# A change to a kernel

A Trainium2 kernel in raw Bass. Each change is traced through the code before it is run; then its result is given, and at the end why.

## The inputs

The reference program's inputs, by name, type and shape:

~~~text
x: float32 [4096, 256]
adj: float32 [4096, 4096]
L0_gnn_W: float32 [4, 64, 64]
L0_gnn_V: float32 [4, 2, 64, 1]
L0_gnn_enc_bn_gamma: float32 [256]
L0_gnn_enc_bn_beta: float32 [256]
L0_gnn_enc_mlp_W: float32 [256, 256]
L0_gnn_enc_mlp_b: float32 [256]
L0_gnn_enc_mlp_bn_gamma: float32 [256]
L0_gnn_enc_mlp_bn_beta: float32 [256]
L0_gnn_dec_mlp_W: float32 [256, 256]
L0_gnn_dec_mlp_b: float32 [256]
L0_gnn_dec_mlp_bn_gamma: float32 [256]
L0_gnn_dec_mlp_bn_beta: float32 [256]
~~~

## The kernel

This version passes the check below. Parts that the changes do not touch are left out, as marked.

~~~python
from contextlib import ExitStack
import concourse.bass as bass
from concourse import mybir
ALU = mybir.AluOpType
ACT = mybir.ActivationFunctionType
F32 = mybir.dt.float32
F16 = mybir.dt.float16
F8 = mybir.dt.float8e4
ds = bass.ds
P = 128
N = 4096
F = 256
H = 4
D = F // H
NT = N // P
NB = F // P
HP = 2
CH = 2048
NCH = N // CH
BK = 512
NC = N // BK
PASSES = NCH * NB
RING = 4
ITS = NT // RING
# ... lines 25 to 28 left out
LO_SCALE = 2048.0
GI = 512
NG = N // GI
GT = GI // P
def build(nc, xT, x, adjT, W, WT, V, enc_g, enc_b, encm_WT, encm_bias, encm_g, encm_b,
          decm_WT, decm_bias, decm_g, decm_b, out):
    adj8 = nc.dram_tensor("adj8", [N, N // 4], F32, kind="Internal").ap()
    f1_d = nc.dram_tensor("f1_d", [H, N], F32, kind="Internal").ap()
    den_d = nc.dram_tensor("den_d", [H, N], F32, kind="Internal").ap()
    rec_d = nc.dram_tensor("rec_d", [H, N], F32, kind="Internal").ap()
    with ExitStack() as ctx:
        def sb(name, shape, dt=F32):
            return ctx.enter_context(nc.sbuf_tensor(name, shape, dt))
        def sem(name):
            return ctx.enter_context(nc.semaphore(name))
        vals = sb("vals", [P, NT, F])
        agg = sb("agg", [P, NB, N])
        ering = sb("ering", [P, RING, HP * CH])
        f1b = sb("f1b", [P, 2, HP, CH])
        io = sb("io", [P, 8192])
        vx = sb("vx", [P, RING, HP, D + 1])
        wm = sb("wm", [P, NB, P + 2 * H])
        wtbd = sb("wtbd", [P, NB, P])
        vbd = sb("vbd", [P, NB, 2 * H])
        wenc = sb("wenc", [P, NB, F])
        wdec = sb("wdec", [P, NB, F])
        cols = sb("cols", [P, NB, 8])
        f2h = sb("f2h", [P, NT, H])
        dsm = sb("dsm", [P, 32])
        rsm = sb("rsm", [P, 32])
        ident = sb("ident", [P, P])
        ones16 = sb("ones16", [P, 2], F16)
# ... lines 61 to 67 stand in the diff
        degs = sb("degs", [P, GT, 8])
        ps = ctx.enter_context(nc.psum_tensor("ps", [P, 8, BK], F32))
        mask_w = io[:, 0:RING * CH // 4].rearrange("p (s n) -> p s n", s=RING)
        mask = io[:, 0:RING * CH // 4].bitcast(F8).rearrange("p (s n) -> p s n", s=RING)
        stage = io[:, 2048:6144].rearrange("p (s n) -> p s n", s=2)
# ... lines 73 to 105 stand in the diff
            return sum(first_visit(q) for q in range(p))
        def reload(p):
            return p - visit(p)
        def chunk(p):
            return (p % PASSES) // NB
        def pair(p):
            return p % NB
        def tile_of(it, u):
            return it * RING + u
        def evacuations(p):
            return 4 * (p + 1) if p < PASSES else 4 * PASSES + 2 * (p + 1 - PASSES)
        def very_first(p, it):
            return p == 0 and isinstance(it, int) and it == 0
        def held(eng):
            eng.sem_inc(s["held"], 1)
# ... lines 121 to 147 stand in the diff
                for u in range(RING):
                    n = tile_of(it, u)
                    k = visit(p) * NT + n
# ... lines 151 to 167 left out
            def spread_den(p):
                sp.wait_ge(s["evacuated"], evacuations(p))
                for h in range(HP):
                    sp.dma_start(den_d[pair(p) * HP + h:pair(p) * HP + h + 1, chunk(p) * CH:(chunk(p) + 1) * CH],
                                 rden[D * h:D * h + 1, :]).then_inc(s["den_stored"], 16)
                sp.wait_ge(s["den_stored"], 32 * (p + 1))
                for h in range(HP):
                    src = den_d[pair(p) * HP + h, chunk(p) * CH:(chunk(p) + 1) * CH]
                    sp.dma_start(dsm[D * h:D * h + D, :], src.rearrange("(q c) -> q c", c=32))\
                        .then_inc(s["den_in"], 16)
            def spread_rec(p):
                sp.wait_ge(s["rec_made"], 2 * (p + 1))
                for h in range(HP):
                    dst = rec_d[pair(p) * HP + h, chunk(p) * CH:(chunk(p) + 1) * CH]
                    sp.dma_start(dst.rearrange("(q c) -> q c", c=32), rsm[D * h:D * h + D, :])\
                        .then_inc(s["rec_stored"], 16)
                sp.wait_ge(s["rec_stored"], 32 * (p + 1))
                load_rec(p)
# ... lines 186 to 189 left out
            for p in range(2 * PASSES):
                tiles = bring_adj if first_visit(p) else load_masks
                if p == 1:
                    for k in range(RING):
                        sp.wait_ge(adj_stored[k], 16 * ITS)
                if p == NB + 1:
# ... lines 196 to 203 stand in the diff
                tiles(p, 1)
                if 1 <= p < PASSES:
                    spread_rec(p - 1)
                if 1 <= p and p + 1 < 2 * PASSES:
                    sp.wait_ge(s["tanh_done"], NT * p)
# ... lines 209 to 217 stand in the diff
            sp.dma_start(xn, x.rearrange("(t p) f -> p t f", p=P)).then_inc(s["xn_in"], 16)
            sp.wait_ge(s["agg_done"], 2 * PASSES)
            adj_v = adj8.rearrange("(t p) n -> p t n", p=P)
            def load_group(g, slot):
                sp.dma_start(adjg_w[:, slot, :, :], adj_v[:, :, ds(g * (GI // 4), GI // 4)]).then_inc(adjg_in[slot], 16)
# ... lines 223 to 229 stand in the diff
                for v in range(2):
                    sp.wait_ge(s["u_full"], GT * (2 * gg + v + 1))
                    load_group(2 * gg + v + 2, v)
                    store_group(2 * gg + v)
# ... lines 234 to 240 stand in the diff
            pool.memset(wtbd[:, :, :], 0.0).then_inc(s["zeroed"], 1)
            pool.memset(vbd[:, :, :], 0.0).then_inc(s["zeroed"], 1)
            pool.memset(ident[:, :], 0.0).then_inc(s["ident_set"], 1)
            pool.wait_ge(s["ident_set"], 1)
            pool.affine_select(out=ident[:, :], in_=ident[:, :], compare_op=ALU.not_equal, fill=1.0,
                               base=0, pattern=[[-1, P]], channel_multiplier=1).then_inc(s["ident_set"], 1)
# ... lines 247 to 249 left out
            pool.memset(eps[:, 1:2], EPS_LN).then_inc(s["ones_set"], 1)
            pool.wait_ge(s["ones_set"], 4)
            def steps(p, it):
# ... lines 253 to 267 stand in the diff
                                     vals[:, ds(n, 1), pair(p) * P:(pair(p) + 1) * P]
                                     .rearrange("p a (h d) -> p (a h) d", h=HP)).then_inc(s["vx_ready"], 1)
            for p in range(2 * PASSES):
# ... lines 271 to 277 stand in the diff
        @block.scalar
        def _(act):
            def tanh(p, it, u):
                n = tile_of(it, u)
# ... lines 282 to 287 stand in the diff
                                          bias=f2h[:, ds(n, 1), k],
                                          scale=0.5)
                last.then_inc(s["tanh_done"], 1)
            def exp(p, n, slot):
                act.wait_ge(s["tanh_done"], NT * p + n + 1)
                act.activation(ering[:, slot, :], ering[:, slot, :], ACT.Exp, scale=0.5)\
                    .then_inc(s["e_ready"], 1)
            def steps(p, it):
                for u in range(RING):
# ... lines 297 to 349 stand in the diff
                    act.activation(utmp[:, k, :], ps[:, k, F:2 * F], ACT.Copy, scale=1.0 / LO_SCALE)\
                        .then_inc(s["lo_scaled"], 1)
                    act.activation(degs[:, k, 0:1], ps[:, 4 + k, 0:1], ACT.Sqrt).then_inc(s["deg_sqrt"], 1)
                    act.wait_ge(s["y_step"], 3 * (GT * g + k) + 3)
                    act.activation(degs[:, k, 7:8], lnmv[:, k, 1:2], ACT.Sqrt, bias=eps[:, 1:2])\
                        .then_inc(s["y_sqrt"], 1)
        @block.vector
        def _(dve):
# ... lines 358 to 368 stand in the diff
                    bank = ps[:, 4 + u, 0:NB * (P + 2 * H)].rearrange("p (b c) -> p b c", b=NB)
                    dve.wait_ge(s["xw_full"], n + 1)
                    dve.tensor_copy(vals[:, ds(n, 1), :].rearrange("p a (b c) -> p (a b) c", b=NB), bank[:, :, 0:P])
                    for b in range(NB):
                        last = dve.tensor_scalar(f2h[:, ds(n, 1), b * HP:(b + 1) * HP],
# ... lines 374 to 387 stand in the diff
                        .then_inc(s["p_ready"], 1)
            def evacuate(p):
                dve.wait_ge(s["e_used"], NT * (p + 1))
                for h in range(HP):
                    rows = slice(D * h, D * h + D)
# ... lines 393 to 398 left out
            def reciprocals(p):
                dve.wait_ge(s["den_in"], 32 * (p + 1))
                dve.tensor_scalar(dsm[:, :], dsm[:, :], TINY, None, ALU.max).then_inc(s["rec_made"], 1)
                dve.wait_ge(s["rec_made"], 2 * p + 1)
                dve.reciprocal(rsm[:, :], dsm[:, :]).then_inc(s["rec_made"], 1)
            def normalise(p):
# ... lines 405 to 417 stand in the diff
                ins.then_inc(s["bn_step"], 1)
                dve.wait_ge(s["bn_step"], step[0])
            def bn_coefficients(k, gamma, beta):
                for b in range(NB):
                    last = dve.bn_aggr(mv[:, b, :], stats[:, b, :, :].rearrange("p c s -> p (c s)"))
# ... lines 423 to 481 stand in the diff
                masks(p, 2)
                if 1 <= p and p != PASSES:
                    normalise(p - 1)
                with dve.Fori(3, ITS) as it:
# ... lines 486 to 526 stand in the diff
                    r = GT * g + k
                    d = degs[:, k, :]
# ... lines 529 to 532 left out
                    dve.tensor_copy(d[:, 1:2], ps[:, 4 + k, 0:1]).then_inc(s["u_free"], 1)
                    dve.tensor_scalar(d[:, 2:3], d[:, 0:1], EPS_NORM, None, ALU.max).then_inc(s["deg_step"], 1)
# ... lines 535 to 537 left out
                    dve.tensor_scalar(d[:, 4:5], d[:, 3:4], 1.0, None, ALU.add).then_inc(s["deg_step"], 1)
                    dve.wait_ge(s["deg_step"], 7 * r + 4)
                    dve.wait_ge(s["u_free"], GT + r + 1)
                    dve.tensor_tensor(d[:, 5:6], d[:, 4:5], d[:, 1:2], ALU.mult).then_inc(s["deg_step"], 1)
# ... lines 542 to 544 left out
                    dve.tensor_tensor(d[:, 6:7], d[:, 6:7], d[:, 4:5], ALU.mult).then_inc(s["deg_step"], 1)
# ... lines 546 to 552 left out
                    held(dve)
                    dve.bn_aggr(lnmv[:, k, :], lnst[:, k, :]).then_inc(s["y_step"], 1)
# ... lines 555 to 561 stand in the diff
        def _(pe):
            pe.wait_ge(s["w_in"], 16 * 4 * H)
            for b in range(NB):
                last = pe.matmul(ps[:, 0, b * 2 * H:(b + 1) * 2 * H], wtbd[:, b, :], vbd[:, b, :],
# ... lines 566 to 586 stand in the diff
                for u in range(RING):
                    n = tile_of(it, u)
# ... lines 589 to 593 left out
                    for h in range(HP):
# ... lines 595 to 597 left out
                        for c in range(4):
                            last = pe.matmul(ps[0:D + 1, 4 * h + c, :], vx[:, u, h, :],
# ... lines 600 to 655 stand in the diff
                    pe.wait_ge(adjg_in[v], 16 * (gg + 1))
                    for k in range(GT):
# ... lines 658 to 663 stand in the diff
                        last.then_inc(s["u_full"], 1)
def kernel(x, adj, L0_gnn_W, L0_gnn_V, L0_gnn_enc_bn_gamma, L0_gnn_enc_bn_beta, L0_gnn_enc_mlp_W,
# ... lines 666 to 670 left out
    x, adj, W = np.asarray(x), np.asarray(adj), np.asarray(L0_gnn_W)
# ... lines 672 to 689 left out
~~~

## The check

Each version is built for the chip and then run in the instruction-level simulator with its race detector on. The run must end, and the outputs must be finite and agree with the reference within bounds. A version can fail by a data race, a semaphore race, a deadlock, NaN or inf, wrong values, a read of memory that it has not written, or a refusal by the build. The simulator fills memory that was never written with NaN and refuses most reads of bytes that still belong to an earlier tile. The race detector takes semaphore waits and drains, with what follows from them, as order. Queue order serves between TensorE's matmuls and transposes, except in the row-tile case below; on another engine it does not order a compute instruction's write after an earlier compute instruction's read, whatever the distance. It also counts as data races, when nothing orders them, two engines on one PSUM bank and 32-partition quadrant, reads included; two matmuls from different row tiles of one tiling mode into one bank and quadrant; and two Pool instructions in which different Q7 cores both read or both write the same 16 partitions, the cores being counted from each operand's start partition. A wait on an engine's compute instruction covers its earlier compute instructions. Most reads of SBUF or PSUM bytes last written under another tensor's name are refused, padding included.

## Change 1, to the kernel above

~~~diff
--- before.py
+++ after.py
@@ -61,7 +61,7 @@
         eps = sb("eps", [P, 2])
         stats = sb("stats", [P, NB, NC, 6])
         mv = sb("mv", [P, NB, 2])
-        bnc = sb("bnc", [P, NB, 4])
+        bnc = sb("bnc", [P, 3, NB, 4])
         lnst = sb("lnst", [P, NT, 6])
         lnmv = sb("lnmv", [P, NT, 2])
         lnsd = sb("lnsd", [P, NT, 2])
@@ -73,33 +73,33 @@
         rden = io[:, 6144:8192]
         adjg_w = io[:, :].rearrange("p (s t n) -> p s t n", s=2, t=NT)
         adjg = io[:, :].bitcast(F8).rearrange("p (s t n) -> p s t n", s=2, t=NT)
-        xTs = ering[:, 0:2, :]
+        xTs = ering[:, 2:4, :]
         f1row = agg[0:H, 0, :]
-        h_enc = ering[:, 0:2, :]
-        tmp_enc = ering[:, 2:4, :].rearrange("p a (k n) -> p a k n", n=BK)
+        tmp_enc = io[:, 2048:6144].rearrange("p (a k n) -> p a k n", a=2, n=BK)
+        tmp_dec = f1b[:, :, :, :].rearrange("p a h (k n) -> p a (h k) n", n=BK)
         yc = ering[:, 0:2, :]
         xn = ering[:, 2:4, :].rearrange("p a (t f) -> p (a t) f", f=F)
-        tmp_dec = f1b[:, :, :, :].rearrange("p a h (k n) -> p a (h k) n", n=BK)
         x1s = ering[:, 0:2, :].bitcast(F16).rearrange("p a (t c) -> p (a t) c", c=2 * F)
         dtmp = f1b[:, 0, :, :].rearrange("p h (k f) -> p (h k) f", f=F)
         utmp = f1b[:, 1, :, :].rearrange("p h (k f) -> p (h k) f", f=F)
         ybuf = agg[:, 0, :].rearrange("p (k f) -> p k f", f=F)
         s = {k: sem(k) for k in (
-            "zeroed", "w_in", "x_in", "mlp_in", "cols_in", "ident_set", "ones_set",
+            "zeroed", "w_in", "mlp_in", "cols_in", "ident_set", "ones_set",
             "wv_done", "wv_copied", "xw_full", "xw_free", "f1_full", "f1_copied", "f1_stored",
             "tanh_done", "e_ready", "p_ready", "e_used", "vx_ready", "mask_conv",
-            "evacuated", "stats_done", "den_stored", "den_in", "rec_made", "rec_stored", "rden_in", "agg_done",
-            "bn_mv", "bn_sd", "bn_step", "xn_ready", "z_full", "e_made", "z_free",
-            "elu_step", "emb_ready", "tr_full", "tr_copied", "yc_full", "yc_exp", "yc_done",
-            "xn_in", "ln_step", "ln_sd", "x1_done", "hi_made", "d_made", "lo_made",
-            "u_full", "u_free", "lo_scaled", "deg_step", "deg_sqrt", "y_step", "y_sqrt", "y_ready",
-            "fin_step", "held")}
+            "evacuated", "den_stored", "den_in", "rec_made", "rec_stored", "rden_in", "agg_done",
+            "stats_done", "scaled", "bn_mv", "bn_sd", "bn_step", "xn_ready", "z_full", "z_free", "elu_step", "y_step0",
+            "h_ready", "y_full", "y_free", "yc_ready", "tr_full", "tr_copied", "emb_ready",
+            "xn_in", "sum_ready", "ln_aggr", "ln_sd", "ln_rec", "x1_done", "hi_made",
+            "d_made", "lo_made", "u_full", "u_free", "lo_scaled", "deg_step", "deg_sqrt", "y_step",
+            "y_sqrt", "y_ready", "fin_step", "held")}
+        x_in = [sem(f"x_in{k}") for k in range(4)]
         f1_in = [sem(f"f1_in{b}") for b in range(2)]
         mask_in = [sem(f"mask_in{k}") for k in range(RING)]
         stage_in = [sem(f"stage_in{k}") for k in range(2)]
         adj_stored = [sem(f"adj_stored{k}") for k in range(RING)]
         adjg_in = [sem(f"adjg_in{k}") for k in range(2)]
-        y_free = [sem(f"y_free{k}") for k in range(GT)]
+        out_free = [sem(f"out_free{k}") for k in range(GT)]
         def first_visit(p):
             return p in (0, NB)
         def visit(p):
@@ -121,27 +121,31 @@
         block = ctx.enter_context(nc.Block())
         @block.sync
         def _(sp):
-            for b in range(NB):
-                sp.dma_start(xTs[:, b, :], xT[b * P:(b + 1) * P, :]).then_inc(s["x_in"], 16)
             sp.wait_ge(s["zeroed"], 3)
             with nc.allow_non_contiguous_dma(reason="single columns of the small V"):
                 for h in range(H):
                     rows, b, c = slice(D * (h % 2), D * (h % 2) + D), h // 2, D * (h % 2)
-                    sp.dma_start(wm[rows, b, c:c + D], W[h]).then_inc(s["w_in"], 16)
                     sp.dma_start(wtbd[rows, b, c:c + D], WT[h]).then_inc(s["w_in"], 16)
                     sp.dma_start(vbd[rows, b, h:h + 1], V[h, 0]).then_inc(s["w_in"], 16)
                     sp.dma_start(vbd[rows, b, H + h:H + h + 1], V[h, 1]).then_inc(s["w_in"], 16)
+                    sp.dma_start(wm[rows, b, c:c + D], W[h]).then_inc(s["w_in"], 16)
+                for k in range(4):
+                    c = slice(k * N // 4, (k + 1) * N // 4)
+                    sp.dma_start(xTs[:, :, c], xT.rearrange("(b p) n -> p b n", p=P)[:, :, c]).then_inc(x_in[k], 16)
                 for k, v in enumerate((enc_g, enc_b, encm_bias, encm_g, encm_b, decm_bias, decm_g, decm_b)):
                     sp.dma_start(cols[:, :, k], v.rearrange("(b p) -> p b", p=P)).then_inc(s["cols_in"], 16)
             sp.dma_start(wenc[:, :, :], encm_WT.rearrange("(b p) o -> p b o", p=P)).then_inc(s["mlp_in"], 16)
             sp.dma_start(wdec[:, :, :], decm_WT.rearrange("(b p) o -> p b o", p=P)).then_inc(s["mlp_in"], 16)
-            sp.wait_ge(s["f1_copied"], NC)
-            sp.dma_start(f1_d, f1row).then_inc(s["f1_stored"], 16)
-            sp.wait_ge(s["f1_stored"], 16)
+            def store_f1(c):
+                sp.wait_ge(s["f1_copied"], (c + 1) * NC // NCH)
+                sp.dma_start(f1_d[:, c * CH:(c + 1) * CH], f1row[:, c * CH:(c + 1) * CH])\
+                    .then_inc(s["f1_stored"], 16)
+                sp.wait_ge(s["f1_stored"], 16 * (c + 1))
             def load_f1(p):
                 for h in range(HP):
                     src = f1_d[pair(p) * HP + h:pair(p) * HP + h + 1, chunk(p) * CH:(chunk(p) + 1) * CH]
                     sp.dma_start(f1b[:, p % 2, h, :], src.to_broadcast([P, CH])).then_inc(f1_in[p % 2], 16)
+            store_f1(0)
             load_f1(0)
             load_f1(1)
             def bring_adj(p, it):
@@ -196,8 +200,12 @@
                     for k in range(RING):
                         sp.wait_ge(adj_stored[k], 32 * ITS)
                 tiles(p, 0)
-                if 1 <= p < PASSES:
+                if p == 0:
+                    store_f1(1)
+                if 1 <= p <= PASSES:
                     spread_den(p - 1)
+                if p == PASSES:
+                    spread_rec(p - 1)
                 if p > PASSES:
                     sp.wait_ge(s["agg_done"], p - 1)
                     load_rec(p - 1)
@@ -209,9 +217,6 @@
                     load_f1(p + 1)
                 with sp.Fori(2, ITS) as it:
                     tiles(p, it)
-                if p == PASSES - 1:
-                    spread_den(p)
-                    spread_rec(p)
             sp.wait_ge(s["agg_done"], 2 * PASSES - 1)
             load_rec(2 * PASSES - 1)
             sp.wait_ge(s["e_used"], 2 * PASSES * NT)
@@ -223,7 +228,7 @@
             def store_group(g):
                 for k in range(GT):
                     sp.wait_ge(s["y_ready"], GT * g + k + 1)
-                    sp.dma_start(out[ds(g * GI + k * P, P), :], ybuf[:, k, :]).then_inc(y_free[k], 16)
+                    sp.dma_start(out[ds(g * GI + k * P, P), :], ybuf[:, k, :]).then_inc(out_free[k], 16)
             load_group(0, 0)
             load_group(1, 1)
             with sp.Fori(0, NG // 2 - 1) as gg:
@@ -234,7 +239,7 @@
             for g in range(NG - 2, NG):
                 store_group(g)
             for k in range(GT):
-                sp.wait_ge(y_free[k], 16 * NG + 16)
+                sp.wait_ge(out_free[k], 16 * NG + 16)
         @block.gpsimd
         def _(pool):
             pool.memset(wm[:, :, :], 0.0).then_inc(s["zeroed"], 1)
@@ -253,15 +258,6 @@
                 for u in range(RING):
                     n = tile_of(it, u)
                     m = NT * p + n
-                    if first_visit(p):
-                        k = visit(p) * NT + n
-                        pool.wait_ge(stage_in[u % 2], 16 * (visit(p) * NT // 2 + it * 2 + u // 2 + 1))
-                        if not very_first(p, it):
-                            pool.wait_ge(s["p_ready"], m - RING + 1)
-                            pool.wait_ge(adj_stored[u], 16 * (visit(p) * ITS + it))
-                        held(pool)
-                        pool.tensor_copy(mask[:, u, :], stage[:, u % 2, :], saturate=False)\
-                            .then_inc(s["mask_conv"], 1)
                     if not very_first(p, it):
                         pool.wait_ge(s["e_used"], m - RING + 1)
                     pool.tensor_copy(vx[:, u, :, 0:D],
@@ -271,7 +267,7 @@
                 if p == 0:
                     pool.wait_ge(s["xw_free"], NT)
                 if p == PASSES:
-                    pool.wait_ge(s["tr_copied"], NT)
+                    pool.wait_ge(s["tr_copied"], NT // 2)
                 steps(p, 0)
                 with pool.Fori(1, ITS) as it:
                     steps(p, it)
@@ -282,6 +278,10 @@
                 m = NT * p + n
                 if not very_first(p, it):
                     act.wait_ge(s["e_used"], m - RING + 1)
+                elif u < 2:
+                    act.wait_ge(s["xw_free"], n + 1)
+                else:
+                    act.wait_ge(s["xw_free"], NT)
                 for h in range(HP):
                     k = pair(p) * HP + h
                     last = act.activation(ering[:, u, h * CH:(h + 1) * CH], f1b[:, p % 2, h, :], ACT.Tanh,
@@ -297,53 +297,103 @@
                     tanh(p, it, u)
                     if not (very_first(p % PASSES, it) and u == 0):
                         exp(p, tile_of(it, u) - 1, (u - 1) % RING)
-            def elu_exp(tmp, bias, base, full, done):
-                with act.Fori(0, NC // 2) as i:
-                    for v in range(4):
-                        act.wait_ge(s[full], base + 4 * i + v + 1)
-                        act.activation(tmp[:, 0, v, :], ps[:, v, :], ACT.Exp,
-                                       bias=cols[:, v % 2, bias:bias + 1] if bias is not None else 0.0)\
-                            .then_inc(s[done], 1)
+            def elu_parts(k, v, full, free, room, bank, tmp, slot, bias):
+                act.wait_ge(s[full], k + 1)
+                if not (isinstance(k, int) and k < 4):
+                    act.wait_ge(s[room], k - 3)
+                b = cols[:, v % 2, bias:bias + 1] if bias is not None else 0.0
+                act.activation(tmp[:, 0, slot + v, :], ps[:, bank + v, :], ACT.Exp, bias=b)
+                act.activation(tmp[:, 1, slot + v, :], ps[:, bank + v, :], ACT.Relu, bias=b).then_inc(s[free], 1)
             def bn_sqrt(k):
                 act.wait_ge(s["bn_mv"], k + 1)
-                act.activation(bnc[:, :, 0], mv[:, :, 1], ACT.Sqrt, bias=eps[:, 0:1]).then_inc(s["bn_sd"], 1)
-            def copy_transposed(base):
-                with act.Fori(0, ITS) as it:
-                    for u in range(RING):
-                        act.wait_ge(s["tr_full"], base + it * RING + u + 1)
-                        act.activation(vals[:, ds(it * RING + u, 1), :], ps[:, u:u + 1, 0:F], ACT.Copy)\
-                            .then_inc(s["tr_copied"], 1)
-            act.wait_ge(s["xw_free"], NT)
+                act.activation(bnc[:, k, :, 0], mv[:, :, 1], ACT.Sqrt, bias=eps[:, 0:1]).then_inc(s["bn_sd"], 1)
+            def encoder():
+                def copy_transposed(c, v):
+                    for q in range(2):
+                        act.wait_ge(s["tr_full"], 2 * c + q + 1)
+                        act.activation(vals[:, ds(4 * c + 2 * q, 2), :].rearrange("p a f -> p (a f)"),
+                                       ps[:, 4 + 2 * v + q, :], ACT.Copy).then_inc(s["tr_copied"], 1)
+                def piece(c, v):
+                    for o in range(NB):
+                        elu_parts(2 * c + o, 2 * v + o, "z_full", "z_free", "h_ready", 0, tmp_enc, 0, 2)
+                for c in range(2):
+                    piece(c, c)
+                with act.Fori(1, NC // 2) as i:
+                    for v in range(2):
+                        piece(2 * i + v, v)
+                        copy_transposed(2 * i + v - 2, v)
+                for c in range(NC - 2, NC):
+                    copy_transposed(c, c % 2)
+            def decoder():
+                def y_piece(c, v):
+                    for o in range(NB):
+                        elu_parts(2 * c + o, 2 * v + o, "y_full", "y_free", "yc_ready", 4, tmp_dec, 4, None)
+                def z_piece(c, v):
+                    for o in range(NB):
+                        elu_parts(2 * NC + 2 * c + o, 2 * v + o, "z_full", "z_free", "h_ready", 0, tmp_dec, 0, 5)
+                y_piece(0, 0)
+                for c in range(2):
+                    y_piece(c + 1, (c + 1) % 2)
+                    z_piece(c, c)
+                with act.Fori(1, NC // 2 - 1) as i:
+                    for v in range(2):
+                        y_piece(2 * i + v + 1, (v + 1) % 2)
+                        z_piece(2 * i + v, v)
+                y_piece(NC - 1, 1)
+                z_piece(NC - 2, 0)
+                z_piece(NC - 1, 1)
+            def affine_out(c):
+                for b in range(NB):
+                    a = agg[:, b, c * BK:(c + 1) * BK]
+                    act.activation(a, a, ACT.Identity, scale=bnc[:, 2, b, 1:2], bias=bnc[:, 2, b, 3:4])\
+                        .then_inc(s["emb_ready"], 1)
+            def ln_sqrt(g):
+                act.wait_ge(s["ln_aggr"], 8 * (g + 1))
+                act.activation(lnsd[:, 8 * g:8 * g + 8, 0], lnmv[:, 8 * g:8 * g + 8, 1], ACT.Sqrt,
+                               bias=eps[:, 1:2]).then_inc(s["ln_sd"], 1)
+            def hi(g):
+                act.wait_ge(s["x1_done"], 8 * (g + 1))
+                act.activation(x1s[:, 8 * g:8 * g + 8, 0:F], vals[:, 8 * g:8 * g + 8, :], ACT.Copy)\
+                    .then_inc(s["hi_made"], 1)
+            def lo(g):
+                act.wait_ge(s["d_made"], g + 1)
+                act.activation(x1s[:, 8 * g:8 * g + 8, F:2 * F], dtmp[:, 8 * (g % 2):8 * (g % 2) + 8, :],
+                               ACT.Copy, scale=LO_SCALE).then_inc(s["lo_made"], 1)
+            act.wait_ge(s["ones_set"], 4)
             for p in range(2 * PASSES):
                 if p == PASSES:
                     exp(p - 1, NT - 1, RING - 1)
-                    act.wait_ge(s["cols_in"], 16 * 8)
-                    act.wait_ge(s["ones_set"], 4)
-                    bn_sqrt(0)
-                    elu_exp(tmp_enc, 2, 0, "z_full", "e_made")
-                    bn_sqrt(1)
-                    copy_transposed(0)
                 act.wait_ge(f1_in[p % 2], 32 * (p // 2 + 1))
                 steps(p, 0)
+                if p == PASSES:
+                    act.wait_ge(s["cols_in"], 16 * 8)
+                    bn_sqrt(0)
+                    encoder()
+                    bn_sqrt(1)
                 with act.Fori(1, ITS) as it:
                     steps(p, it)
             exp(2 * PASSES - 1, NT - 1, RING - 1)
-            elu_exp(tmp_dec, None, 0, "yc_full", "yc_exp")
-            elu_exp(tmp_dec, 5, 2 * NC, "z_full", "e_made")
+            decoder()
             bn_sqrt(2)
-            act.wait_ge(s["ln_step"], 2 * NT)
-            act.activation(lnsd[:, :, 0], lnmv[:, :, 1], ACT.Sqrt, bias=eps[:, 1:2]).then_inc(s["ln_sd"], 1)
-            for k in range(4):
-                t = slice(8 * k, 8 * k + 8)
-                act.wait_ge(s["x1_done"], 8 * k + 8)
-                act.activation(x1s[:, t, 0:F], vals[:, t, :], ACT.Copy).then_inc(s["hi_made"], 1)
-                if k > 0:
-                    act.wait_ge(s["d_made"], k)
-                    act.activation(x1s[:, 8 * k - 8:8 * k, F:2 * F], dtmp[:, 8 * (k - 1) % 16:8 * (k - 1) % 16 + 8, :],
-                                   ACT.Copy, scale=LO_SCALE).then_inc(s["lo_made"], 1)
-            act.wait_ge(s["d_made"], 4)
-            act.activation(x1s[:, 24:32, F:2 * F], dtmp[:, 8:16, :], ACT.Copy, scale=LO_SCALE)\
-                .then_inc(s["lo_made"], 1)
+            act.wait_ge(s["bn_step"], 4 * 3)
+            for c in range(4):
+                affine_out(c)
+            ln_sqrt(0)
+            affine_out(4)
+            affine_out(5)
+            ln_sqrt(1)
+            hi(0)
+            affine_out(6)
+            affine_out(7)
+            ln_sqrt(2)
+            hi(1)
+            lo(0)
+            ln_sqrt(3)
+            hi(2)
+            lo(1)
+            hi(3)
+            lo(2)
+            lo(3)
             with act.Fori(0, NG) as g:
                 for k in range(GT):
                     act.wait_ge(s["u_full"], GT * g + k + 1)
@@ -358,11 +408,12 @@
             dve.wait_ge(s["wv_done"], 1)
             dve.tensor_copy(wm[:, :, P:P + 2 * H],
                             ps[:, 0, 0:NB * 2 * H].rearrange("p (b c) -> p b c", b=NB)).then_inc(s["wv_copied"], 1)
-            with dve.Fori(0, NC // 4) as i:
+            def f1_rows(c):
                 for u in range(4):
-                    dve.wait_ge(s["f1_full"], 4 * i + u + 1)
-                    dve.tensor_copy(agg[0:H, 0, ds((4 * i + u) * BK, BK)], ps[0:H, u, :])\
+                    dve.wait_ge(s["f1_full"], 4 * c + u + 1)
+                    dve.tensor_copy(agg[0:H, 0, (4 * c + u) * BK:(4 * c + u + 1) * BK], ps[0:H, u, :])\
                         .then_inc(s["f1_copied"], 1)
+            f1_rows(0)
             with dve.Fori(0, ITS) as it:
                 for u in range(RING):
                     n = tile_of(it, u)
@@ -374,14 +425,21 @@
                                                  bank[:, b:b + 1, P + H + b * HP:P + H + (b + 1) * HP],
                                                  0.5, None, ALU.mult)
                     last.then_inc(s["xw_free"], 1)
-            def masks(p, it):
-                for u in range(RING):
+            f1_rows(1)
+            def masks(p, it, us=range(RING)):
+                for u in us:
                     n = tile_of(it, u)
-                    dve.wait_ge(s["e_ready"], NT * p + n + 1)
                     if first_visit(p):
+                        dve.wait_ge(stage_in[u % 2], 16 * (visit(p) * NT // 2 + it * 2 + u // 2 + 1))
+                        if not very_first(p, it):
+                            dve.wait_ge(adj_stored[u], 16 * (visit(p) * ITS + it))
+                        held(dve)
+                        dve.tensor_copy(mask[:, u, :], stage[:, u % 2, :], saturate=False)\
+                            .then_inc(s["mask_conv"], 1)
                         dve.wait_ge(s["mask_conv"], visit(p) * NT + n + 1)
                     else:
                         dve.wait_ge(mask_in[u], 16 * (reload(p) * ITS + it + 1))
+                    dve.wait_ge(s["e_ready"], NT * p + n + 1)
                     held(dve)
                     e = ering[:, u, :].rearrange("p (h n) -> p h n", h=HP)
                     dve.tensor_tensor(e, e, mask[:, u:u + 1, :].to_broadcast([P, HP, CH]), ALU.mult)\
@@ -405,13 +463,17 @@
                 dve.wait_ge(s["rden_in"], 32 * (p + 1))
                 dve.wait_ge(s["evacuated"], evacuations(p))
                 a = agg[:, pair(p), chunk(p) * CH:(chunk(p) + 1) * CH]
-                dve.tensor_tensor(a, a, rden[:, :], ALU.mult).then_inc(s["agg_done"], 1)
                 if p < PASSES:
+                    dve.tensor_tensor(a, a, rden[:, :], ALU.mult).then_inc(s["agg_done"], 1)
                     dve.wait_ge(s["agg_done"], p + 1)
                     for k in range(4):
                         c = chunk(p) * 4 + k
                         last = dve.bn_stats(stats[:, pair(p), c, :], agg[:, pair(p), c * BK:(c + 1) * BK])
                     return last
+                dve.tensor_tensor(a, a, rden[:, :], ALU.mult).then_inc(s["scaled"], 1)
+                dve.wait_ge(s["scaled"], p - PASSES + 1)
+                dve.tensor_scalar(a, a, bnc[:, 1, pair(p), 1:2], bnc[:, 1, pair(p), 3:4], ALU.mult, ALU.add)\
+                    .then_inc(s["agg_done"], 1)
             step = [0]
             def link(ins):
                 step[0] += 1
@@ -423,59 +485,63 @@
                 last.then_inc(s["bn_mv"], 1)
                 dve.wait_ge(s["bn_mv"], k + 1)
                 dve.wait_ge(s["bn_sd"], k + 1)
-                link(dve.reciprocal(bnc[:, :, 1], bnc[:, :, 0]))
-                link(dve.tensor_tensor(bnc[:, :, 1], bnc[:, :, 1], cols[:, :, gamma], ALU.mult))
-                link(dve.tensor_tensor(bnc[:, :, 2], mv[:, :, 0], bnc[:, :, 1], ALU.mult))
-                link(dve.tensor_tensor(bnc[:, :, 3], cols[:, :, beta], bnc[:, :, 2], ALU.subtract))
-            def affine(buf, b, c, n, name):
-                v = buf[:, b, c:c + n]
-                dve.tensor_scalar(v, v, bnc[:, b, 1:2], bnc[:, b, 3:4], ALU.mult, ALU.add).then_inc(s[name], 1)
-            def elu_plus(src, tmp, dst, bias, base, steps_before):
+                c = bnc[:, k, :, :]
+                link(dve.reciprocal(c[:, :, 1], c[:, :, 0]))
+                link(dve.tensor_tensor(c[:, :, 1], c[:, :, 1], cols[:, :, gamma], ALU.mult))
+                link(dve.tensor_tensor(c[:, :, 2], mv[:, :, 0], c[:, :, 1], ALU.mult))
+                link(dve.tensor_tensor(c[:, :, 3], cols[:, :, beta], c[:, :, 2], ALU.subtract))
+            def h_piece(base, c, v, tmp, src, dst):
+                for o in range(NB):
+                    k, slot = base + 2 * c + o, 2 * v + o
+                    cc = ds(c * BK, BK)
+                    e, r = tmp[:, 0, slot, :], tmp[:, 1, slot, :]
+                    dve.wait_ge(s["z_free"], k + 1)
+                    dve.scalar_tensor_tensor(out=r, in0=e, scalar=1.0, in1=r, op0=ALU.min, op1=ALU.add)\
+                        .then_inc(s["elu_step"], 1)
+                    dve.wait_ge(s["z_full"], base + 2 * c + 2)
+                    dve.wait_ge(s["elu_step"], 2 * k + 1)
+                    dve.scalar_tensor_tensor(out=dst[:, o, cc], in0=r, scalar=-1.0, in1=src[:, o, cc],
+                                             op0=ALU.add, op1=ALU.add).then_inc(s["elu_step"], 1)
+                    dve.wait_ge(s["elu_step"], 2 * k + 2)
+                    dve.bn_stats(stats[:, o, ds(c, 1), :], dst[:, o, cc]).then_inc(s["h_ready"], 1)
+            def yc_piece(c, v):
+                for o in range(NB):
+                    k, slot = 2 * c + o, 4 + 2 * v + o
+                    e, r = tmp_dec[:, 0, slot, :], tmp_dec[:, 1, slot, :]
+                    dve.wait_ge(s["y_free"], k + 1)
+                    dve.scalar_tensor_tensor(out=r, in0=e, scalar=1.0, in1=r, op0=ALU.min, op1=ALU.add)\
+                        .then_inc(s["y_step0"], 1)
+                    dve.wait_ge(s["y_step0"], k + 1)
+                    dve.tensor_scalar(yc[:, o, ds(c * BK, BK)], r, -1.0, None, ALU.add).then_inc(s["yc_ready"], 1)
+            def encoder():
+                bn_coefficients(0, 0, 1)
+                for cc in (slice(0, BK), slice(BK, N)):
+                    for b in range(NB):
+                        dve.tensor_scalar(agg[:, b, cc], agg[:, b, cc], bnc[:, 0, b, 1:2], bnc[:, 0, b, 3:4],
+                                          ALU.mult, ALU.add).then_inc(s["xn_ready"], 1)
+                dve.wait_ge(s["xn_ready"], 2 * NB)
                 with dve.Fori(0, NC // 2) as i:
-                    for v in range(4):
-                        o, c = v % 2, 2 * i + v // 2
-                        cc = ds(c * BK, BK)
-                        at = steps_before + (4 * i + v) * 3
-                        e, u = tmp[:, 0, v, :], tmp[:, 1, v, :]
-                        dve.wait_ge(s["e_made"], base + 4 * i + v + 1)
-                        dve.tensor_scalar(e, e, 1.0, -1.0, ALU.min, ALU.add).then_inc(s["elu_step"], 1)
-                        dve.wait_ge(s["elu_step"], at + 1)
-                        dve.scalar_tensor_tensor(out=u, in0=ps[:, v, :], scalar=cols[:, o, bias:bias + 1],
-                                                 in1=e, op0=ALU.add, op1=ALU.max).then_inc(s["elu_step"], 1)
-                        dve.wait_ge(s["elu_step"], at + 2)
-                        dve.tensor_tensor(dst[:, o, cc], u, src[:, o, cc], ALU.add).then_inc(s["elu_step"], 1)
-                        dve.wait_ge(s["elu_step"], at + 3)
-                        dve.bn_stats(stats[:, o, ds(c, 1), :], dst[:, o, cc]).then_inc(s["z_free"], 1)
-            def elu(tmp, dst, steps_before):
-                with dve.Fori(0, NC // 2) as i:
-                    for v in range(4):
-                        e = tmp[:, 0, v, :]
-                        dve.wait_ge(s["yc_exp"], 4 * i + v + 1)
-                        dve.tensor_scalar(e, e, 1.0, -1.0, ALU.min, ALU.add).then_inc(s["elu_step"], 1)
-                        dve.wait_ge(s["elu_step"], steps_before + 4 * i + v + 1)
-                        dve.tensor_tensor(dst[:, v % 2, ds((2 * i + v // 2) * BK, BK)], ps[:, v, :], e, ALU.max)\
-                            .then_inc(s["yc_done"], 1)
+                    for v in range(2):
+                        h_piece(0, 2 * i + v, v, tmp_enc, agg, agg)
+                dve.wait_ge(s["h_ready"], 2 * NC)
+                bn_coefficients(1, 3, 4)
             for p in range(2 * PASSES):
                 if p == PASSES:
                     evacuate(p - 1)
+                    masks(p, 0, (0, 1))
                     reciprocals(p - 1)
+                    masks(p, 0, (2,))
                     normalise(p - 1).then_inc(s["stats_done"], 1)
                     dve.wait_ge(s["stats_done"], 1)
                     dve.wait_ge(s["cols_in"], 16 * 8)
-                    bn_coefficients(0, 0, 1)
-                    for c in range(NC):
-                        for b in range(NB):
-                            affine(agg, b, c * BK, BK, "xn_ready")
-                    dve.wait_ge(s["xn_ready"], 2 * NC)
-                    elu_plus(agg, tmp_enc, h_enc, 2, 0, 0)
-                    dve.wait_ge(s["z_free"], 2 * NC)
-                    bn_coefficients(1, 3, 4)
-                    for c in range(NC):
-                        for b in range(NB):
-                            affine(h_enc, b, c * BK, BK, "emb_ready")
+                    encoder()
+                    masks(p, 0, (3,))
                 elif p:
+                    masks(p, 0, (0,))
                     evacuate(p - 1)
-                masks(p, 0)
+                    masks(p, 0, (1, 2, 3))
+                else:
+                    masks(p, 0)
                 if 1 <= p < PASSES:
                     reciprocals(p - 1)
                 masks(p, 1)
@@ -486,41 +552,63 @@
                     masks(p, it)
             evacuate(2 * PASSES - 1)
             normalise(2 * PASSES - 1)
-            elu(tmp_dec, yc, 6 * NC)
-            dve.wait_ge(s["yc_done"], 2 * NC)
-            elu_plus(yc, tmp_dec, agg, 5, 2 * NC, 8 * NC)
-            dve.wait_ge(s["z_free"], 4 * NC)
+            yc_piece(0, 0)
+            with dve.Fori(0, NC // 2 - 1) as i:
+                for v in range(2):
+                    yc_piece(2 * i + v + 1, (v + 1) % 2)
+                    h_piece(2 * NC, 2 * i + v, v, tmp_dec, yc, agg)
+            yc_piece(NC - 1, 1)
+            h_piece(2 * NC, NC - 2, 0, tmp_dec, yc, agg)
+            h_piece(2 * NC, NC - 1, 1, tmp_dec, yc, agg)
+            dve.wait_ge(s["h_ready"], 4 * NC)
             bn_coefficients(2, 6, 7)
-            for c in range(NC):
-                for b in range(NB):
-                    affine(agg, b, c * BK, BK, "emb_ready")
+            def sums(g):
+                def tile_stats(j):
+                    dve.wait_ge(s["sum_ready"], j + 1)
+                    for t in range(2 * j, 2 * j + 2):
+                        last = dve.bn_stats(lnst[:, t, :], vals[:, t, :])
+                    return last
+                for j in range(4 * g, 4 * g + 4):
+                    dve.wait_ge(s["tr_full"], 2 * NC + j + 1)
+                    dve.tensor_tensor(vals[:, 2 * j:2 * j + 2, :].rearrange("p a f -> p (a f)"), ps[:, j % 8, :],
+                                      xn[:, 2 * j:2 * j + 2, :].rearrange("p a f -> p (a f)"), ALU.add)\
+                        .then_inc(s["sum_ready"], 1)
+                    if j > 4 * g:
+                        tile_stats(j - 1)
+                link(tile_stats(4 * g + 3))
+                for t in range(8 * g, 8 * g + 8):
+                    dve.bn_aggr(lnmv[:, t, :], lnst[:, t, :]).then_inc(s["ln_aggr"], 1)
+            def norm(g):
+                dve.wait_ge(s["ln_sd"], g + 1)
+                t8 = slice(8 * g, 8 * g + 8)
+                dve.reciprocal(lnsd[:, t8, 1], lnsd[:, t8, 0]).then_inc(s["ln_rec"], 1)
+                dve.wait_ge(s["ln_rec"], g + 1)
+                dve.wait_ge(s["ln_aggr"], 8 * (g + 1))
+                for t in range(8 * g, 8 * g + 8):
+                    dve.tensor_scalar(vals[:, t, :], vals[:, t, :], lnmv[:, t, 0:1], lnsd[:, t, 1:2],
+                                      ALU.subtract, ALU.mult).then_inc(s["x1_done"], 1)
+            def rest(g):
+                t8 = slice(8 * g, 8 * g + 8)
+                dve.wait_ge(s["hi_made"], g + 1)
+                if g >= 2:
+                    dve.wait_ge(s["lo_made"], g - 1)
+                dve.tensor_tensor(dtmp[:, 8 * (g % 2):8 * (g % 2) + 8, :], vals[:, t8, :], x1s[:, t8, 0:F],
+                                  ALU.subtract).then_inc(s["d_made"], 1)
             dve.wait_ge(s["xn_in"], 16)
-            with dve.Fori(0, ITS) as it:
-                for u in range(RING):
-                    n = tile_of(it, u)
-                    dve.wait_ge(s["tr_full"], NT + n + 1)
-                    dve.tensor_tensor(vals[:, ds(n, 1), :], ps[:, u:u + 1, 0:F], xn[:, ds(n, 1), :], ALU.add)\
-                        .then_inc(s["tr_copied"], 1)
-                    dve.wait_ge(s["tr_copied"], NT + n + 1)
-                    dve.bn_stats(lnst[:, ds(n, 1), :], vals[:, ds(n, 1), :]).then_inc(s["ln_step"], 1)
-            dve.wait_ge(s["ln_step"], NT)
-            for n in range(NT):
-                dve.bn_aggr(lnmv[:, n, :], lnst[:, n, :]).then_inc(s["ln_step"], 1)
-            dve.wait_ge(s["ln_sd"], 1)
-            dve.reciprocal(lnsd[:, :, 1], lnsd[:, :, 0]).then_inc(s["ln_step"], 1)
-            dve.wait_ge(s["ln_step"], 2 * NT + 1)
-            for n in range(NT):
-                dve.tensor_scalar(vals[:, n, :], vals[:, n, :], lnmv[:, n, 0:1], lnsd[:, n, 1:2],
-                                  ALU.subtract, ALU.mult).then_inc(s["x1_done"], 1)
-            for k in range(4):
-                t = slice(8 * k, 8 * k + 8)
-                dve.wait_ge(s["hi_made"], k + 1)
-                if k >= 2:
-                    dve.wait_ge(s["lo_made"], k - 1)
-                dve.tensor_tensor(dtmp[:, 8 * k % 16:8 * k % 16 + 8, :], vals[:, t, :], x1s[:, t, 0:F],
-                                  ALU.subtract).then_inc(s["d_made"], 1)
+            sums(0)
+            sums(1)
+            norm(0)
+            sums(2)
+            norm(1)
+            rest(0)
+            sums(3)
+            norm(2)
+            rest(1)
+            norm(3)
+            rest(2)
+            rest(3)
             for k in range(GT):
-                dve.memset(ybuf[:, k, 0:1], 0.0).then_inc(y_free[k], 16)
+                dve.memset(ybuf[:, k, 0:1], 0.0).then_inc(out_free[k], 16)
             dve.memset(degs[:, :, :], 0.0).then_inc(s["u_free"], GT)
             with dve.Fori(0, NG) as g:
                 for k in range(GT):
@@ -555,7 +643,7 @@
                     dve.wait_ge(s["y_sqrt"], r + 1)
                     dve.reciprocal(lnsd[:, k, 1:2], degs[:, k, 7:8]).then_inc(s["fin_step"], 1)
                     dve.wait_ge(s["fin_step"], r + 1)
-                    dve.wait_ge(y_free[k], 16 * g + 16)
+                    dve.wait_ge(out_free[k], 16 * g + 16)
                     dve.tensor_scalar(ybuf[:, k, :], utmp[:, k, :], lnmv[:, k, 0:1], lnsd[:, k, 1:2],
                                       ALU.subtract, ALU.mult).then_inc(s["y_ready"], 1)
         @block.tensor
@@ -566,21 +654,28 @@
                                  start=True, stop=True)
             last.then_inc(s["wv_done"], 1)
             pe.wait_ge(s["wv_copied"], 1)
-            pe.wait_ge(s["x_in"], 16 * NB)
-            for c in range(NC):
+            def f1_rows(c):
                 if c >= 4:
                     pe.wait_ge(s["f1_copied"], c - 3)
+                if c % 2 == 0:
+                    pe.wait_ge(x_in[c // 2], 16)
                 for b in range(NB):
                     last = pe.matmul(ps[0:H, c % 4, :], wm[:, b, P:P + H], xTs[:, b, c * BK:(c + 1) * BK],
                                      start=(b == 0), stop=(b == NB - 1))
                 last.then_inc(s["f1_full"], 1)
+            for c in range(4):
+                f1_rows(c)
             for n in range(NT):
                 if n >= RING:
                     pe.wait_ge(s["xw_free"], n - RING + 1)
+                if n % 8 == 0:
+                    pe.wait_ge(x_in[n // 8], 16)
                 for b in range(NB):
                     last = pe.matmul(ps[:, 4 + n % RING, b * (P + 2 * H):(b + 1) * (P + 2 * H)],
                                      xTs[:, b, n * P:(n + 1) * P], wm[:, b, :], start=True, stop=True)
                 last.then_inc(s["xw_full"], 1)
+            for c in range(4, NC):
+                f1_rows(c)
             pe.wait_ge(s["xw_free"], NT)
             pe.wait_ge(s["f1_copied"], NC)
             def steps(p, it):
@@ -600,56 +695,65 @@
                                              ering[:, u, h * CH + c * BK:h * CH + (c + 1) * BK],
                                              start=start, stop=stop)
                     last.then_inc(s["e_used"], 1)
-            def mlp(w, src, base, ready, free):
-                for c in range(NC):
-                    if ready:
-                        pe.wait_ge(s[ready], 2 * c + 2)
-                    for o in range(NB):
-                        k = 2 * c + o
-                        if k >= 4:
-                            pe.wait_ge(s[free], base + k - 3)
+            def z_chunk(w, src, c, base):
+                for o in range(NB):
+                    k = base + 2 * c + o
+                    if k >= 4:
+                        pe.wait_ge(s["z_free"], k - 3)
+                    for b in range(NB):
+                        last = pe.matmul(ps[:, k % 4, :], w[:, b, o * P:(o + 1) * P],
+                                         src[:, b, c * BK:(c + 1) * BK], start=(b == 0), stop=(b == NB - 1))
+                    last.then_inc(s["z_full"], 1)
+            def transposes(c, bank):
+                for q in range(2):
+                    for t in range(2):
                         for b in range(NB):
-                            last = pe.matmul(ps[:, k % 4, :], w[:, b, o * P:(o + 1) * P],
-                                             src[:, b, c * BK:(c + 1) * BK], start=(b == 0), stop=(b == NB - 1))
-                        last.then_inc(s["z_full"], 1)
-            def transposes(src, base):
-                for n in range(NT):
-                    if n % 4 == 0:
-                        pe.wait_ge(s["emb_ready"], 2 * base // NT * NC + 2 * (n // 4) + 2)
-                    if n >= RING:
-                        pe.wait_ge(s["tr_copied"], base + n - RING + 1)
-                    for b in range(NB):
-                        last = pe.transpose(ps[:, n % RING, b * P:(b + 1) * P], src[:, b, n * P:(n + 1) * P],
-                                            ident[:, :])
+                            n = 4 * c + 2 * q + t
+                            last = pe.transpose(ps[:, bank + q, t * F + b * P:t * F + (b + 1) * P],
+                                                agg[:, b, n * P:(n + 1) * P], ident[:, :])
                     last.then_inc(s["tr_full"], 1)
             for p in range(2 * PASSES):
                 if p == PASSES:
                     pe.wait_ge(s["mlp_in"], 32)
-                    pe.wait_ge(s["evacuated"], 4 * PASSES)
-                    mlp(wenc, agg, 0, "xn_ready", "z_free")
-                    pe.wait_ge(s["z_free"], 2 * NC)
                     pe.wait_ge(s["ident_set"], 2)
-                    transposes(h_enc, 0)
-                    pe.wait_ge(s["tr_copied"], NT)
+                    pe.wait_ge(s["evacuated"], evacuations(p - 1))
+                    for c in range(NC + 2):
+                        if c < NC:
+                            pe.wait_ge(s["xn_ready"], NB if c == 0 else 2 * NB)
+                            z_chunk(wenc, agg, c, 0)
+                        if c >= 2:
+                            pe.wait_ge(s["h_ready"], 2 * (c - 1))
+                            if c >= 4:
+                                pe.wait_ge(s["tr_copied"], 2 * (c - 3))
+                            transposes(c - 2, 4 + 2 * (c % 2))
+                    pe.wait_ge(s["tr_copied"], 2 * NC)
                 steps(p, 0)
                 with pe.Fori(1, ITS - 1) as it:
                     steps(p, it)
                 steps(p, ITS - 1)
-            for c in range(NC):
-                if c == 0:
-                    pe.wait_ge(s["agg_done"], 2 * PASSES)
+            def y_chunk(c):
+                pe.wait_ge(s["agg_done"], 2 * PASSES if c >= NC // NCH else 2 * PASSES - NB)
                 for o in range(NB):
                     k = 2 * c + o
                     if k >= 4:
-                        pe.wait_ge(s["yc_done"], k - 3)
-                    pe.matmul(ps[:, k % 4, :], wtbd[:, o, :], agg[:, o, c * BK:(c + 1) * BK],
-                              start=True, stop=True).then_inc(s["yc_full"], 1)
-            pe.wait_ge(s["yc_done"], 2 * NC)
-            mlp(wdec, yc, 2 * NC, None, "z_free")
+                        pe.wait_ge(s["y_free"], k - 3)
+                    pe.matmul(ps[:, 4 + k % 4, :], wtbd[:, o, :], agg[:, o, c * BK:(c + 1) * BK],
+                              start=True, stop=True).then_inc(s["y_full"], 1)
+            pe.wait_ge(s["evacuated"], evacuations(2 * PASSES - 1))
+            y_chunk(0)
+            y_chunk(1)
+            for c in range(NC):
+                pe.wait_ge(s["yc_ready"], 2 * c + 2)
+                z_chunk(wdec, yc, c, 2 * NC)
+                if c + 2 < NC:
+                    y_chunk(c + 2)
             pe.wait_ge(s["z_free"], 4 * NC)
-            transposes(agg, NT)
-            pe.wait_ge(s["tr_copied"], 2 * NT)
-            pe.wait_ge(s["lo_made"], 4)
+            pe.wait_ge(s["y_free"], 2 * NC)
+            for c in range(NC):
+                pe.wait_ge(s["emb_ready"], 2 * c + 2)
+                if c >= 4:
+                    pe.wait_ge(s["sum_ready"], 2 * (c - 3))
+                transposes(c, 2 * (c % 4))
             with pe.Fori(0, NG // 2) as gg:
                 for v in range(2):
                     g = 2 * gg + v
@@ -658,6 +762,8 @@
                         pe.wait_ge(s["u_free"], GT * g + k + 1)
                         held(pe)
                         for t in range(NT):
+                            if k == 0 and t % 8 == 0:
+                                pe.wait_ge(s["lo_made"], t // 8 + 1)
                             w = adjg[:, v, t, k * P:(k + 1) * P]
                             pe.matmul(ps[:, 4 + k, 0:2], w, ones16[:, :], start=(t == 0), stop=(t == NT - 1))
                             last = pe.matmul(ps[:, k, :], w, x1s[:, t, :], start=(t == 0), stop=(t == NT - 1))
~~~

### Trace

1. Hunks in order.
- `bnc` gains an axis of 3. `xTs` moves from `ering[:, 0:2]` to `ering[:, 2:4]`, `tmp_enc` moves to `io[:, 2048:6144]`, and `h_enc` goes.
- The semaphore names are regrouped; `x_in` becomes four; `y_free[k]` becomes `out_free[k]`.
- SP: x loads come in quarters, `store_f1(c)` stores f1 by half, and the den/rec work of pass 3 moves into p=4.
- Pool: the mask conversion goes, and `tr_copied` is awaited at `NT // 2`.
- ACT: `tanh` gains first-trip waits, `act.wait_ge(s["xw_free"], NT)` goes from the head, and the ELU parts, encoder, decoder, affine and LN are restructured.
- DVE: `f1_rows(0)` runs before the xw loop and `f1_rows(1)` after it; masks are converted on DVE; encoder and decoder pieces are new.
- PE: `f1_rows(c)` is split 0..3 before and 4..7 after the xw matmuls; z, y and transpose chunks interleave.

2. Shapes and space. `bnc` grows from 32 to 96 bytes a partition, which is small. `tmp_enc` takes 4096 floats as 2 x 4 x 512, slots 0..3. `tmp_dec` takes 2 x 8 x 512, with z in slots 0..3 and y in 4..7. Indices stay inside. `stage` shares `io[:, 2048:6144]` with `tmp_enc`, but `first_visit` holds only for p = 0 and 2, so staging has ended by p=4. `rden` begins at 6144. No overlap.

3. The DVE mask write. The removed Pool block held `pool.wait_ge(s["p_ready"], m - RING + 1)`. Does the new DVE `tensor_copy` into `mask[:, u, :]` have order after the multiply that read the slot four tiles earlier? Queue order does not serve. For tile m the last `e_ready` wait on DVE is the one for m-1, raised by `exp` of m-1. In ACT's `steps`, `tanh(p, it, u)` stands before that `exp`, and it waits `s["e_used"], m - RING + 1`. PE raises that count only after consuming the product of tile m-4, which follows its `p_ready`. Example m=8: `e_ready` 8 follows ACT's wait for `e_used` 5, which follows the product of tile 4. The read of slot 0 is therefore complete. At p=2, it=0, u=0 the preceding exp of pass 1 is likewise issued after `tanh(2, 0, 0)`. The stored copy is covered by `adj_stored[u]`. Closed.

4. Start of the run, the moved `xTs`. `ering` has slots of HP*CH = 4096 floats. Thus `xTs[:, 0, n]` is `ering[:, 2, n]`, and `xTs[:, 1, n]` is `ering[:, 3, n]`. The old code kept ACT out of all slots until `xw_free` reached 32, when every f1 matmul had already been issued before the xw matmuls. Now PE issues: `f1_rows` 0..3 (columns 0..2047), 32 xw tiles, then `for c in range(4, NC): f1_rows(c)`, reading `xTs[:, b, c * BK:(c + 1) * BK]`, columns 2048..4095 of both slots.

5. Who writes these slots next? ACT at p=0, it=0. For u=0 and 1 it waits `s["xw_free"], n + 1`, which is 1 and 2, and writes slots 0 and 1, no longer x. That is sound, since only `f2h` of that tile is needed. For u=2 it waits `s["xw_free"], NT`, then writes `ering[:, 2, 0:2048]` (h=0) and `ering[:, 2, 2048:4096]` (h=1). For u=3 the same happens on slot 3.

6. Question: does `xw_free` = 32 or anything else place that write after `f1_rows` 4..7? `xw_free` 32 comes from DVE after `xw_full` 32, which is on the last xw matmul. A wait covers PE instructions up to that matmul; the `f1_rows` 4..7 stand behind it in PE's queue. They are not covered.

7. The other ACT waits before u=2: `ones_set` 4 from Pool; `f1_in[0]` 32; `tanh_done` 1 for exp of tile 0 and 2 for exp of tile 1 (ACT itself). `f1_in[0]` comes from `load_f1(0)`, after `store_f1(0)`, whose wait is `(0 + 1) * NC // NCH` = 4 on `f1_copied`. These four counts are DVE's `f1_rows(0)`, banks 0..3 of c = 0..3. The second half is awaited only by `store_f1(1)`, issued after `tiles(0, 0)`, and by PE's own `f1_copied` NC. Neither lies before ACT's tanh u=2. Nothing orders the read and the write.

8. Timing of the pair. On PE, c=4 needs `f1_copied` 1 and `x_in[2]`, both long met, so it can start right after the last xw tile. There are eight fp32 matmuls of 512 columns. The Trainium skill's TensorE page gives 512 columns about 216 ns warm for an isolated one-pass matmul, so eight take at least about 1.7 us; it also has matmuls run in program order. Meanwhile DVE does a copy and two small scalings, then ACT is released. The write to `ering[:, 2, 2048:4096]` comes close to the reads of c = 4..7, b=0, and x could be overwritten by tanh values. Even where PE wins, no wait of ACT covers it, and the race detector counts order, not luck.

9. Remaining places, briefly. At p=4 DVE takes masks 0 and 1, `reciprocals(3)`, mask 2, then the encoder; mask 3 needs `exp` of tile 3, issued by ACT in `steps(4, 1)` after `encoder()` and `bn_sqrt(1)`. PE runs its encoder, then tile 0, raising `e_used` for ACT's tanh in slot 0. No cycle appears. SP's `spread_den(3)` and `spread_rec(3)` follow `tiles(4, 0)` and need `evacuated` 16 and `rec_made` 8, both before the encoder.

10. Encoder banks. z uses 0..3 and transposes 4..7. `transposes(c - 2, ...)` from c=4 waits `tr_copied` 2*(c-3), so chunk 2 waits for 2 copies, those of chunk 0 in the same banks. `elu_parts` room waits `h_ready` k-3, with DVE the reader of that slot. These hold.

11. Tail: y banks 4..7, z banks 0..3; the embedding transposes use all eight after `z_free` 32 and `y_free` 16, then `sum_ready` 2*(c-3) for reuse. Consistent.

12. Weighing: the early space and legality checks raise nothing, and no deadlock was found. The unordered pair in steps 4 to 7 is present on every schedule and stands at the first pass, ahead of any comparison of values. If the values alone were compared, wrong f1 could show as well, but the detector meets the access first. The forecast is a data race between PE's `f1_rows` reads of `xTs` and ACT's `tanh` write to `ering` slot 2.

Verdict before the run: it fails with a data race (chance of passing: 4 in 100).

### Result

The version failed with a data race.

~~~text
RaceCondition: Single-core race (core 0)
WRITE(ering) without proper synchronization with prior op READ(ering) which is PE instruction #75, but this WRITE is only synchronized with PE instructions through #74.
Prior Instruction I-4869 :  PE Matmult wait:S[x_in2]>=16 out=[dt.float32@ps_set:[[4096, 4], [1, 512]]] in=[dt.float32@ering_set+10240:[[16384, 128], [1, 512]], dt.float32@wm_set+128:[[272, 128], [1, 4]]] start_tensor_calc=True stop_tensor_calc=False tile_size=(128, 32) tile_position=(0, 0) 
Current Instruction I-1564 : ACT Activation out=[dt.float32@ering_set+10240:[[16384, 128], [1, 2048]]] in=[dt.float32@f1b_set+2048:[[8192, 128], [1, 2048]], dt.float32@f2h_set+9:[[128, 128], [4, 1]], 0.5, 0] func=ActivationFunctionType.Tanh  update:S[tanh_done]++1
~~~

## Trying a fix

Steps 4 to 7 found this. The READ, PE #75 at `ering_set+10240`, is `f1_rows(4)`, b=0; #74 is the last xw matmul. The WRITE is `tanh(0, 0, 2)`, h=1. ACT must also wait for `f1_full` = NC, which covers both x slots.

~~~diff
--- before.py
+++ after.py
@@ -283,4 +283,5 @@
                 else:
                     act.wait_ge(s["xw_free"], NT)
+                    act.wait_ge(s["f1_full"], NC)
                 for h in range(HP):
                     k = pair(p) * HP + h
~~~

`f1_full` 8 comes after the last read of `xTs`, so tanh on slots 2 and 3 is ordered. No cycle arises: `f1_rows` 4 to 7 need only `f1_copied` 1 to 4, from DVE's `f1_rows(0)`, and x loads that SP issues early. `xw_free` stays for `f2h`. The remaining risk is a later fault in the encoder, decoder or tail that this early stop hid; their counts and bank reuse recount cleanly. Chance of passing: 84 in 100.

The patched version passed the check.

The pass confirms that waiting for `f1_full` = NC orders the reads of `xTs` before the `tanh` writes, and that no later fault stops this check; the patched version was not run on a chip. It cures the fault. It gives up a small overlap: the h=0 halves of slots 2 and 3 hold columns that `f1_rows` 4 to 7 do not read, yet they wait too. Slots 0 and 1 hold no x, so no other place needs the wait.

## Why change 1 failed

The rule comes from the check: semaphore waits are order, and a wait on an engine's compute instruction covers that instruction and its earlier compute instructions, not those behind it. The Trainium skill's overview says that the engines are unsynchronized and meet only through semaphores. Before the change all f1 matmuls stood ahead of the xw ones in PE's queue, so the wait for `xw_free` covered them. Whether the chip would lose x is a matter of timing: ACT first writes h = 0, whose columns the moved matmuls do not read, and only then h = 1.

The trace in hindsight. Steps 4 to 7 decided it: the moved f1 matmuls, the moved `xTs` and the uncovered wait. Step 7 is false in one place: it lists, among the waits before u=2, "2 for exp of tile 1". In ACT's `steps`, each `tanh` precedes the `exp` of the tile before, so ahead of tanh u=2 only the exp of tile 0 has run, with `tanh_done` 1; the wait for 2 comes after it. The finding is unaffected. The trace named no second fault. The patched version's pass settles, for the check only, the mask, encoder and tail doubts of steps 3 and 9 to 11. Step 8's timing stays open: no run measured it.

To carry over. When an engine's reads are moved behind the instruction whose completion a semaphore reports, list every consumer that relied on that count to free the operands, and check that the count still covers the moved reads.
